# A change to a kernel

A Trainium2 kernel in raw Bass. Each change is traced through the code before it is run; then its result is given, and at the end why.

## The inputs

From the reference program:

~~~python
kernel_name = 'mk_adaln_ffn_d2_seqx_r4_6b02e6'
~~~

The reference program's inputs, by name, type and shape:

~~~text
x: float32 [32, 64, 512]
itok_B_0_7: int32 [32]
itok_Bx257_0_4111: int32 [32, 257]
itok_B_37_3939: int32 [32]
L0_cond_weights: float32 [8, 64, 64]
L0_ffn_gate_w: float32 [1408, 512]
L0_ffn_up_w: float32 [1408, 512]
L0_ffn_down_w: float32 [512, 1408]
L0_ffn_gate_s: float32 [1408]
L0_ffn_up_s: float32 [1408]
L0_ffn_down_s: float32 [512]
L1_cond_Wq: float32 [512, 512]
L1_cond_Wk: float32 [256, 512]
L1_cond_Wv: float32 [256, 512]
L1_cond_Wo: float32 [512, 512]
L1_cond_q_norm_scale: float32 [64]
L1_cond_k_norm_scale: float32 [64]
L1_cond_k_blocks: float32 [4112, 4, 16, 64]
L1_cond_v_blocks: float32 [4112, 4, 16, 64]
L1_ffn_gate_w: float32 [8, 512]
L1_ffn_W: float32 [512, 512]
L1_ffn_atoms: float32 [64, 4096]
L1_ffn_expert_atom_weights: float32 [8, 64]
L1_ffn_importance: float32 [8, 4096]
L1_ffn_mask_idx: int32 [4096]
~~~

## The kernel

This version passes the check below. Parts that the changes do not touch are left out, as marked.

~~~python
from contextlib import ExitStack
import numpy as np
import concourse.bass as bass
from concourse import mybir
F32 = mybir.dt.float32
F32R = mybir.dt.float32r
I32 = mybir.dt.int32
ALU = mybir.AluOpType
ACT = mybir.ActivationFunctionType
AX = mybir.AxisListType.X
P = 128
B, C, T = 32, 64, 512
TOK = B * C
KT = T // P
# ... lines 15 to 22 left out
H, G, HD = 8, 4, 64
HALF = HD // 2
NQK = H + G
BLOCK, WINDOW, NBLK = 16, 256, 257
POOL_ROWS = 16 * NBLK * BLOCK
KEYS = WINDOW + C
# ... lines 29 to 33 left out
SCALE = 256.0 ** -0.5
EPS = 1e-6
E, A, NS = 8, 64, 4096
# ... lines 37 to 40 left out
MASKED = -1.0e30
# ... lines 42 to 53 left out
def kernel_body(nc, x, kv_lens, subjects, tables, cond_w, gate_t, up_t, down_t, gate_s, up_s, down_s,
# ... lines 55 to 59 left out
    table_dram = nc.dram_tensor("table_dram", (TBL + P, E), F32, kind="Internal").ap()
    sbuf_map = [(nc.sbuf_base + 31) // 32 * 32]
    def place(name, shape, dt=F32):
        off = sbuf_map[0]
        sbuf_map[0] = off + (int(np.prod(shape[1:])) * 4 + 31) // 32 * 32
        return nc.alloc_sbuf_tensor_at(name, list(shape), dt, offset=off)
    with ExitStack() as ctx:
        def sem(name):
            return ctx.enter_context(nc.semaphore(name))
# ... lines 69 to 74 left out
        band = place("band", (P, KEYS))
        jrow = place("jrow", (P, KEYS))
        before = place("before", (P, E, E))
        route_w = place("route_w", (P, KT, E))
# ... lines 79 to 90 left out
        tot = place("tot", (P, SCH, E))
# ... lines 92 to 95 left out
        zero8 = place("zero8", (P, E))
        RCOLS = T // 4
        wexp = place("wexp", (P, RCOLS, E))
# ... lines 99 to 118 left out
        earlier = place("earlier", (P, SCH))
# ... lines 120 to 122 left out
        wt = place("wt", (P, SCH, E))
        sig = place("sig", (P, SCH, E))
        eaw = place("eaw", (E, A))
        eaw_s = place("eaw_s", (E, 4))
        eawT = place("eawT", (A, E))
# ... lines 128 to 136 left out
        jrow_i = place("jrow_i", (P, KEYS), I32)
        dist_i = place("dist_i", (P, KEYS), I32)
        dist = place("dist", (P, KEYS))
# ... lines 140 to 162 left out
        slot_val = place("slot_val", (P, E))
        slot_idx = place("slot_idx", (P, 1), I32)
        raw_at = sbuf_map[0]
        raw = place("raw", (P, 2, NQK * HD))
        sq = place("sq", (P, NQK * HD))
        q_out = place("q_out", (P, 2, T))
        kv_out = place("kv_out", (P, 2, T))
        layer0_end = sbuf_map[0]
        sbuf_map[0] = max(raw_at, prologue_end)
        oh = place("oh", (P, B, SLOTS))
        tb_f = place("tb_f", (P, B, SLOTS))
        tb_i = place("tb_i", (P, B, SLOTS), I32)
        kv_i = place("kv_i", (P, B), I32)
        kv_f = place("kv_f", (P, B))
        kvq_i = place("kvq_i", (P, B), I32)
        kvr_i = place("kvr_i", (P, B), I32)
        kvq = place("kvq", (P, B))
        kvr = place("kvr", (P, B))
        slot0 = place("slot0", (P, B))
        jcol_i = place("jcol_i", (P, NCH), I32)
        jcol = place("jcol", (P, NCH))
        posk_i = place("posk_i", (P, B, NCH), I32)
        slot_i = place("slot_i", (P, B, NCH), I32)
        off_i = place("off_i", (P, B, NCH), I32)
        rel = place("rel", (P, B, NCH))
        off_f = place("off_f", (P, B, NCH))
        kblk = place("kblk", (P, B, NCH))
        seg_rel = place("seg_rel", (P, B))
        seg_lo = place("seg_lo", (P, B, SEG))
        seg_hi = place("seg_hi", (P, B, SEG))
        seg_t = place("seg_t", (P, B, SEG))
        bbase_i = place("bbase_i", (P, B), I32)
        bbase = place("bbase", (P, B))
        io21_i = place("io21_i", (P, SLOTS), I32)
        io21 = place("io21", (P, SLOTS))
        index_end = sbuf_map[0]
# ... lines 199 to 205 stand in the diff
        kv_t = [[place(f"kv_t{u}{b}", (P, NCH, T)) for b in range(2)] for u in range(2)]
        idx_c = [place(f"idx_c{u}", (P, 2 * NCH), I32) for u in range(2)]
# ... lines 208 to 217 stand in the diff
        nmx = place("nmx", (P, 8))
        rsum = place("rsum", (P, 8))
        rinv = place("rinv", (P, 8))
        o_sb = place("o_sb", (P, 2, G * HD))
        oT = place("oT", (P, 2, 2, 2, C))
        yT_hi = place("yT_hi", (P, KT, P))
        yT_lo = place("yT_lo", (P, KT, P))
        lg = place("lg", (P, E))
        gtr = place("gtr", (P, E, E))
        eqr = place("eqr", (P, E, E))
        rt = place("rt", (P, 8, E))
        layer1_end = sbuf_map[0]
        assert max(index_end, layer0_end, layer1_end) <= nc.sbuf_usable_end, (
            index_end, layer0_end, layer1_end, nc.sbuf_usable_end)
        print("sbuf", index_end, prologue_end, layer0_end, layer1_end, nc.sbuf_usable_end)
        bank = [psum(f"bank{i}", [P, 2, T]) for i in range(4)]
        def bk(n):
            return bank[n // 2][:, n % 2, :]
        weights_loaded = sem("weights_loaded")
        ffn_loaded = [sem(f"ffn_loaded{k}") for k in range(3)]
        wexp_full = sem("wexp_full")
        table_init = sem("table_init")
        TABLE_INIT = 16 * (T // RCOLS * KT + 1)
        kv_loaded = sem("kv_loaded")
        consts_loaded = sem("consts_loaded")
        tables_loaded = [sem(f"tables_loaded{k}") for k in range(2)]
        iotas = sem("iotas")
        sparse_loaded = sem("sparse_loaded")
        p_dve = sem("p_dve")
        eaw_max = sem("eaw_max")
        eaw_exp = sem("eaw_exp")
        eaw_norm = sem("eaw_norm")
        eaw_T = sem("eaw_T")
        eaw_Tsb = sem("eaw_Tsb")
# ... lines 252 to 267 left out
        def load_blocks(eng, first, end, loaded):
            with eng.Fori(first, end) as b:
                q = eng.snap(eng.value_load(kv_i[0:1, bass.ds(b, 1)], min_val=0, max_val=(NBLK - 1) * BLOCK - C - 1) >> 4)
# ... lines 271 to 273 left out
        def load_x(eng, g):
            eng.dma_start(xc[:, :, :], x[bass.ds(g * GT, GT), :].rearrange("(k p) t -> p k t", p=P)).then_inc(xc_loaded, 16)
            for s in range(SPG):
                r = eng.value_load(subj[0:1, bass.ds(g * SPG + s, 1)], min_val=0, max_val=NSUB - 1)
                half = s % 2 * C
                eng.dma_start(cw[half:half + C, s // 2, half:half + C], cond_w[bass.ds(r, 1), :, :].rearrange("a c d -> (a c) d")).then_inc(cw_loaded, 16)
        with nc.Block() as block:
            @block.sync
            def _(sp):
# ... lines 283 to 285 left out
                for h in range(2):
                    with nc.allow_non_contiguous_dma(reason="32 lengths"):
                        sp.dma_start(kvt_i[h * C:(h + 1) * C, :], by_half[h:h + 1, :].to_broadcast([C, PAIRS])).then_inc(consts_loaded, 16)
# ... lines 289 to 302 left out
            def _(pool):
# ... lines 304 to 311 left out
                pool.iota(bbase_i[:, :], [[C, B]], base=1, channel_multiplier=0).then_inc(iotas, 1)
                pool.iota(jrow_i[:, :], [[1, KEYS]], base=0, channel_multiplier=0).then_inc(iotas, 1)
                pool.iota(dump_i[:, :], [[0, 1]], base=TBL, channel_multiplier=1).then_inc(iotas, 1)
                for h in range(2):
                    pool.wait_ge(iotas, 5 + 2 * h)
                    pool.iota(tpos_i[h * C:(h + 1) * C, :], [[0, 1]], base=0, channel_multiplier=1).then_inc(iotas, 1)
                    pool.iota(dist_i[h * C:(h + 1) * C, :], [[1, KEYS]], base=0, channel_multiplier=-1).then_inc(iotas, 1)
# ... lines 319 to 324 left out
                pool.affine_select(out=before[:, :, :], in_=before[:, :, :], compare_op=ALU.is_gt, fill=0.0,
                                   base=0, pattern=[[1, E], [-1, E]], channel_multiplier=0).then_inc(ident_ready, 1)
# ... lines 327 to 329 left out
            def _(act):
                act.dma_start(wT_sb[:, :, :], w_t.rearrange("(c p) r -> p c r", p=P)).then_inc(w_loaded, 16)
                act.wait_ge(sparse_loaded, 16 * 5)
                for w, (to, src) in enumerate(((gate_raw, gate_t), (up_raw, up_t), (down_raw, down_t))):
# ... lines 334 to 338 left out
                act.dma_start(route_w[:, :, :], route_t.rearrange("(k p) n -> p k n", p=P)).then_inc(weights_loaded, 16)
                act.activation(sig[:, :, :], sig[:, :, :], ACT.Sigmoid).then_inc(sig_ready, 1)
                act.wait_ge(eaw_max, 1)
                act.activation(eaw[:, :], eaw[:, :], ACT.Exp, bias=eaw_s[:, 1:2], accum_out=eaw_s[:, 2:3]).then_inc(eaw_exp, 1)
                for w, (to, loaded) in enumerate(((gate_w, gate_raw), (up_w, up_raw), (down_w, down_raw))):
                    act.wait_ge(bits_seen, w + 1)
                    act.activation(to[:, :, :], loaded[:, :, :], ACT.Copy)
# ... lines 346 to 350 left out
            def _(pe):
                pe.wait_ge(ident_ready, 6)
                pe.wait_ge(eaw_norm, 1)
                pe.transpose(bk(0)[0:A, 0:E], eaw[:, :], ident[0:E, 0:E]).then_inc(eaw_T, 1)
                pe.wait_ge(eaw_Tsb, 1)
                for s in range(SCH):
                    mm = pe.matmul(bk(1)[:, s * E:(s + 1) * E], atoms_sb[:, s, :], eawT[:, :], start=True, stop=True)
                mm.then_inc(delta_ps, 1)
                pe.wait_ge(wt_ready, 1)
                pe.wait_ge(eq_ready, 1)
                for s in range(SCH):
                    mm = pe.matmul(bk(2)[:, s * E:(s + 1) * E], mrow[:, s, :], wt[:, s, :], start=True, stop=True)
                mm.then_inc(tot_ps, 1)
# ... lines 364 to 366 left out
            def _(dve):
# ... lines 368 to 391 left out
                dve.tensor_scalar(band[:, :], band[:, :], -MASKED, MASKED, ALU.mult, ALU.add).then_inc(p_dve, 1)
# ... lines 393 to 413 left out
                dve.tensor_copy(eawT[:, :], bk(0)[0:A, 0:E]).then_inc(eaw_Tsb, 1)
# ... lines 415 to 435 left out
                dve.tensor_tensor(wt[:, :, :], bk(1)[:, 0:SCH * E].rearrange("p (s e) -> p s e", e=E), sig[:, :, :], ALU.mult).then_inc(wt_ready, 1)
                chunks = [w[:, :, :].rearrange("p k n -> p (k n)").bitcast(I32)[:, c * INTER:(c + 1) * INTER]
                          for w in (gate_raw, up_raw, down_raw) for c in range(KT)]
                for c, chunk in enumerate(chunks):
# ... lines 440 to 446 left out
                    if c % KT == KT - 1:
                        dve.sem_inc(bits_seen, 1)
# ... lines 449 to 461 left out
                dve.tensor_scalar(turns[:, :, :], turns[:, :, :], MAGIC, None, ALU.subtract).then_inc(p_dve, 1)
# ... lines 463 to 480 left out
                dve.tensor_copy(tot[:, :, :], bk(2)[:, 0:SCH * E].rearrange("p (s e) -> p s e", e=E)).then_inc(p_dve, 1)
# ... lines 482 to 524 left out
        with nc.Block() as block:
# ... lines 526 to 558 left out
            def _(pe):
                pe.wait_ge(weights_loaded, WEIGHTS)
                def project(g):
                    pe.wait_ge(xc_loaded, g * 16 + 16)
                    pe.wait_ge(cw_loaded, g * (16 * SPG) + 16 * SPG)
                    for k in range(KT):
                        for j in range(TPG):
                            mm = pe.matmul(bk(k)[:, j * P:(j + 1) * P], xc[:, j, k * P:(k + 1) * P], cw[:, j, :],
                                           start=True, stop=True)
                        mm.then_inc(proj_ps, 1)
                def all_groups(form):
                    gate, up, down_rows = (gate_w, up_w, down_w) if form == F32R else (gate_raw, up_raw, down_raw)
                    def group(g, last):
                        def gate_up(i):
# ... lines 573 to 578 left out
                            for w, half in ((gate, 0), (up, 1)):
                                for k in range(KT):
                                    for n, part in enumerate((hT_hi, hT_lo)):
                                        mm = pe.matmul(bk(2 * (i % 2) + half), w[:, k, i * P:(i + 1) * P],
                                                       part[:, k, :].bitcast(form), start=(k == 0 and n == 0), stop=(k == KT - 1 and n == 1))
                            mm.then_inc(gu_ps, 1)
                        def down(i):
# ... lines 586 to 588 left out
                            for j in range(TPG):
                                for n, part in enumerate((hdn_hi, hdn_lo)):
                                    mm = pe.matmul(bk(4 + j), part[:, i % 3, j * P:(j + 1) * P].bitcast(form),
                                                   down_rows[:, i, :], start=(i == 0 and n == 0), stop=(i == IT - 1 and n == 1))
                                if i == IT - 1 or j == TPG - 1:
                                    mm.then_inc(down_ps, 1)
                        def turn(j):
                            pe.wait_ge(res_ready, g * TPG + j + 1)
                            for k in range(KT):
                                mm = pe.transpose(bk(4 + j)[:, k * P:(k + 1) * P], x1[:, j, k * P:(k + 1) * P], ident[:, :])
                            mm.then_inc(x1T_ps, 1)
                        def qkv(j):
# ... lines 601 to 605 left out
                            for half in range(2):
                                for k in range(KT):
                                    mm = pe.matmul(bk(2 * (j % 2) + half), x1T[:, k, j * P:(j + 1) * P], wqkv[:, k, half * T:(half + 1) * T],
                                                   start=(k == 0), stop=(k == KT - 1))
                            mm.then_inc(qkv_ps, 1)
# ... lines 611 to 635 left out
            def _(act):
                act.sem_inc(x1T_ready, 1)
                act.sem_inc(qkv_copied, 2)
                def high_h(g, k):
                    act.wait_ge(proj_ps, g * KT + k + 1)
                    act.activation(hT_hi[:, k, :].bitcast(F32R), bk(k), ACT.Copy).then_inc(h_hi, 1)
                def group(g, last):
                    def high_hdn(i):
# ... lines 644 to 646 left out
                        act.activation(hdn_hi[:, i % 3, :].bitcast(F32R), hdn[:, i % 2, :], ACT.Copy).then_inc(hdn_hi_ready, 1)
                    for i in range(IT):
                        act.wait_ge(gu_ps, g * IT + i + 1)
                        act.activation(silu[:, i % 2, :], bk(2 * (i % 2)), ACT.Silu, scale=gs[:, i:i + 1]).then_inc(silu_ready, 1)
# ... lines 651 to 653 left out
                    def x1T_copy(j):
                        act.wait_ge(x1T_ps, g * TPG + j + 1)
                        act.activation(x1T[:, :, j * P:(j + 1) * P], bk(4 + j).rearrange("p (k n) -> p k n", n=P), ACT.Copy).then_inc(x1T_ready, 1)
                    def qkv_copy(j):
# ... lines 658 to 661 left out
                        act.activation(raw[:, j % 2, :], bank[j % 2][:, :, :].rearrange("p a n -> p (a n)")[:, 0:NQK * HD], ACT.Copy)
                        act.activation(kv_out[:, j % 2, G * HD:], bk(2 * (j % 2) + 1)[:, G * HD:], ACT.Copy).then_inc(qkv_copied, 1)
# ... lines 664 to 687 left out
            def _(dve):
                dve.sem_inc(qk_ready, 2)
                for s in x1_stored + q_stored + kv_stored:
                    dve.sem_inc(s, 16)
# ... lines 692 to 703 left out
                def slot_places():
                    istep(dve.tensor_scalar(slot0[:, :], kvq[:, :], float(WINDOW // BLOCK), 0.0, ALU.subtract, ALU.max),
# ... lines 706 to 713 left out
                    istep(dve.tensor_tensor(rel[:, :, :], rel[:, :, :], slot0[:, :].unsqueeze(2).to_broadcast([P, B, NCH]), ALU.subtract))
# ... lines 715 to 717 left out
                def segment(i):
                    istep(dve.scalar_tensor_tensor(out=seg_rel[:, :], in0=kvq[:, :], scalar=float(i), in1=slot0[:, :],
                                                   op0=ALU.add, op1=ALU.subtract),
# ... lines 721 to 723 left out
                def segment_rows():
                    istep(dve.tensor_scalar(seg_t[:, :, :], seg_t[:, :, :], 0.0, None, ALU.max),
                          dve.tensor_scalar(seg_hi[:, :, :], seg_hi[:, :, :], float(C), None, ALU.min),
                          dve.tensor_scalar(seg_start[:, :, :], seg_start[:, :, :], float(BLOCK), None, ALU.mult))
                    number = bbase[:, :].unsqueeze(2).to_broadcast([P, B, SEG])
                    istep(dve.tensor_tensor(seg_lo[:, :, :], seg_t[:, :, :], number, ALU.add),
                          dve.tensor_tensor(seg_len[:, :, :], seg_hi[:, :, :], seg_t[:, :, :], ALU.subtract),
                          dve.tensor_tensor(seg_start[:, :, 0], seg_start[:, :, 0], kvr[:, :], ALU.add))
                    istep(dve.scalar_tensor_tensor(out=seg_key[:, :, :], in0=seg_lo[:, :, :], scalar=KEY, in1=seg_start[:, :, :],
                                                   op0=ALU.add, op1=ALU.subtract))
# ... lines 734 to 744 left out
                def low_h(g, k):
                    dve.wait_ge(h_hi, g * KT + k + 1)
                    dve.tensor_tensor(hT_lo[:, k, :].bitcast(F32R), bk(k), hT_hi[:, k, :], ALU.subtract).then_inc(h_ready, 1)
                def group(g, last, first=False):
                    n = Count()
                    def owners(c):
# ... lines 751 to 756 left out
                        dve.tensor_tensor(own_v[:, :, :], addr.unsqueeze(2).to_broadcast(full), wide(seg_start), ALU.subtract).then_inc(d0, 1)
# ... lines 758 to 763 left out
                        dve.sem_inc(own_gate, 1)
# ... lines 765 to 769 left out
                    def own_rows():
# ... lines 771 to 779 left out
                        dve.tensor_tensor(found[:, :], found[:, :], owned[:, :], ALU.subtract).then_inc(d0, 1)
# ... lines 781 to 783 left out
                    def low_hdn(i):
                        dve.wait_ge(hdn_hi_ready, g * IT + i + 1)
                        dve.tensor_tensor(hdn_lo[:, i % 3, :].bitcast(F32R), hdn[:, i % 2, :], hdn_hi[:, i % 3, :],
                                          ALU.subtract).then_inc(hdn_split, 1)
# ... lines 788 to 810 left out
                    def rotate(j):
# ... lines 812 to 830 left out
                        for part, (first, second, op) in enumerate(((x_lo, x_hi, ALU.subtract), (x_hi, x_lo, ALU.add))):
# ... lines 832 to 843 left out
                        dve.sem_inc(qk_ready, 1)
# ... lines 845 to 859 left out
                    if first:
                        dve.sem_inc(d0, OWN_STEPS)
# ... lines 862 to 865 left out
                    group(g, False)
                group(GROUPS - 1, True)
            @block.gpsimd
            def _(pool):
                Q = T // RCOLS
                for c in range(KT):
                    for h in range(Q):
                        if Q * c + h >= 1:
                            pool.wait_ge(table_init, 16 * (Q * c + h))
                        part = wT_sb[:, c, h * RCOLS:(h + 1) * RCOLS]
                        pool.tensor_copy(wexp[:, :, :], part.unsqueeze(2).to_broadcast([P, RCOLS, E])).then_inc(wexp_full, 1)
                        pool.wait_ge(wexp_full, Q * c + h + 1)
                        pool.dma_start(table_dram[c * P * T:(c + 1) * P * T, :].rearrange("(p h r) e -> p h (r e)", p=P, h=Q)[:, h, :],
                                       wexp[:, :, :].rearrange("p r e -> p (r e)")).then_inc(table_init, 16)
                pool.dma_start(table_dram[TBL:TBL + P, :], zero8[:, :]).then_inc(table_init, 16)
                pool.wait_ge(table_init, TABLE_INIT)
                with pool.Fori(0, SCH) as s:
                    pool.tensor_copy(slot_idx[:, :], table_idx[:, bass.ds(s, 1)]).then_inc(slot_ready, 1)
                    pool.tensor_copy(slot_val[:, :], tot[:, bass.ds(s, 1), :].rearrange("p a e -> p (a e)")).then_inc(slot_ready, 1)
                    pool.wait_ge(slot_ready, s * 2 + 2)
                    pool.sem_inc(slot_taken, 1)
                    pool.indirect_dma_start(table_dram, bass.IndirectOffsetOnAxis(slot_idx[:, 0:1], 0), slot_val[:, :], None,
                                            compute_op=ALU.add).then_inc(entry_added, 16)
                    pool.wait_ge(entry_added, s * 16 + 16)
        if dbg == 1:
            return locals()
        wo_loaded = sem("wo_loaded")
        piece_loaded = [sem(f"piece_loaded{r}") for r in range(2)]
        piece_hi = sem("piece_hi")
        experts_ready = sem("experts_ready")
        idx_copied = sem("idx_copied")
        idx_taken = sem("idx_taken")
        kv_gathered = [sem(f"kv_gathered{u}") for u in range(2)]
        q_loaded = [sem(f"q_loaded{u}") for u in range(2)]
# ... lines 900 to 908 stand in the diff
        sm_ready = sem("sm_ready")
        nmx_ready = sem("nmx_ready")
        prob_ready = sem("prob_ready")
        pT_ps = sem("pT_ps")
        pT_ready = sem("pT_ready")
        o_ps = sem("o_ps")
        o_ready = sem("o_ready")
        oT_ps = sem("oT_ps")
        oT_ready = sem("oT_ready")
        yT_ps = sem("yT_ps")
        yT_ready = sem("yT_ready")
        lg_ps = sem("lg_ps")
        lg_read = sem("lg_read")
        lg_negmax = sem("lg_negmax")
        lg_exp = sem("lg_exp")
        rw_ready = sem("rw_ready")
        mix_ps = sem("mix_ps")
        mix_done = sem("mix_done")
        mask_step = sem("mask_step")
        rinv_step = sem("rinv_step")
        route_step = sem("route_step")
        ROUTE_STEPS = 11
        GATHERS = 16 * (4 + 2 * NCH)
        def each_pair(eng, pair):
            pair(0, 0, None, (1, 1, 0))
            with eng.Fori(0, PAIRS // 2 - 1) as i:
                pair(i * 2 + 1, 1, i * 2, (i * 2 + 2, 0, i + 1))
                pair(i * 2 + 2, 0, i * 2 + 1, (i * 2 + 3, 1, i + 1))
            pair(PAIRS - 1, 1, PAIRS - 2, None)
        with nc.Block() as block:
            @block.sync
            def _(sp):
                sp.dma_start(wo[:, :, :], wo_t.rearrange("(k p) n -> p k n", p=P)).then_inc(wo_loaded, 16)
                sp.dma_start(q_t[:, 0, :], q_dram[0:P, :]).then_inc(q_loaded[0], 16)
                for k in range(KT):
                    for r in range(PIECES):
                        if k * PIECES + r >= 2:
                            sp.wait_ge(experts_ready, k * PIECES + r - 1)
                        sp.dma_start(stage[:, r % 2, :, :], table_dram[k * P * T:(k + 1) * P * T, :].rearrange(
                            "(p r) e -> p r e", p=P)[:, r * PIECE:(r + 1) * PIECE, :]).then_inc(piece_loaded[r % 2], 16)
                sp.dma_start(acc[:, 0, :], x1_dram[0:P, :]).then_inc(acc_loaded[0], 16)
                sp.dma_start(q_t[:, 1, :], q_dram[P:2 * P, :]).then_inc(q_loaded[1], 16)
                sp.dma_start(acc[:, 1, :], x1_dram[P:2 * P, :]).then_inc(acc_loaded[1], 16)
                with sp.Fori(1, PAIRS // 2) as i:
                    for u in range(2):
                        sp.wait_ge(qT_ps, i * 2 + (u + 1))
                        sp.dma_start(q_t[:, u, :], q_dram[bass.ds(i * (2 * P) + u * P, P), :]).then_inc(q_loaded[u], 16)
                        sp.wait_ge(out_stored[u], i * 16 + 16)
                        sp.dma_start(acc[:, u, :], x1_dram[bass.ds(i * (2 * P) + u * P, P), :]).then_inc(acc_loaded[u], 16)
            @block.gpsimd
            def _(pool):
                with pool.Fori(0, PAIRS // 2) as i:
                    for u in range(2):
                        cols = bass.ds(i * (4 * NCH) + u * (2 * NCH), 2 * NCH)
                        pool.tensor_copy(idx_c[u][:, :], own_cache[:, cols]).then_inc(idx_copied, 1)
                        pool.tensor_copy(idx_n[u][:, :], own_new[:, cols]).then_inc(idx_copied, 1)
                        pool.wait_ge(idx_copied, i * 4 + (2 * u + 2))
                        pool.sem_inc(idx_taken, 1)
                        pool.wait_ge(o_ps, i * 4 + (2 * u + 2))
                        pool.sem_inc(idx_taken, 1)
                        for b in range(2):
                            for c in range(2):
                                pool.indirect_dma_start(kv_t[u][b][:, c, :], None, kv_cache,
                                                        bass.IndirectOffsetOnAxis(idx_c[u][:, b * NCH + c:b * NCH + c + 1], 0),
                                                        bounds_check=POOL_ROWS - 1, oob_is_err=False).then_inc(kv_gathered[u], 16)
                        pool.wait_ge(kv_gathered[u], i * GATHERS + 16 * 4)
                        pool.sem_inc(idx_taken, 1)
                        for b in range(2):
                            for c, rows in enumerate(KCH):
                                pool.indirect_dma_start(kv_t[u][b][0:rows, c, :], None, kv_dram,
                                                        bass.IndirectOffsetOnAxis(idx_n[u][0:rows, b * NCH + c:b * NCH + c + 1], 0),
                                                        bounds_check=TOK - 1, oob_is_err=False).then_inc(kv_gathered[u], 16)
                        pool.wait_ge(kv_gathered[u], i * GATHERS + GATHERS)
                        pool.sem_inc(idx_taken, 1)
            @block.tensor
# ... lines 984 to 989 stand in the diff
                        for n, (y, w) in enumerate(((yT_hi, experts_hi), (yT_hi, experts_lo), (yT_lo, experts_hi))):
                            mm = pe.matmul(bk(5 + 2 * (e % 2)), y[:, k, :].bitcast(F32R), w[:, k, e, :].bitcast(F32R),
                                           start=(k == 0 and n == 0), stop=(k == KT - 1 and n == 2))
                    mm.then_inc(mix_ps, 1)
                def turn_k(pr, b):
                    p, u, use = pr
                    for gp in range(2):
                        for c, rows in enumerate(KCH):
                            mm = pe.transpose(bk(5 + 2 * gp)[:, c * P:c * P + rows], kv_t[u][b][0:rows, c, gp * P:(gp + 1) * P],
                                              ident[0:rows, 0:rows])
                    mm.then_inc(kT_ps, 1)
                def turn_q(pr):
                    p, u, use = pr
                    pe.wait_ge(q_loaded[u], use * 16 + 16)
                    for k in range(KT):
                        mm = pe.transpose(bk(6)[:, k * P:(k + 1) * P], q_t[:, u, k * P:(k + 1) * P], ident[:, :])
                    mm.then_inc(qT_ps, 1)
                def pair(p, u, mix, nxt):
                    def score(s):
                        b, gp, g = s // 4, s // 2 % 2, s % 2
                        rows = slice(g * HD, (g + 1) * HD)
                        if s == 0:
# ... lines 1012 to 1026 stand in the diff
                        if mix is not None:
                            mix_expert(mix, s)
                        pe.wait_ge(pT_ready, p * 8 + (s + 1))
                        b, g = s // 4, s % 4
                        for c, rows in enumerate(KCH):
                            mm = pe.matmul(bk(2 if b else 6)[:, g * HD:(g + 1) * HD], pT[0:rows, s % 2, c, :],
                                           kv_t[u][b][0:rows, c, (G + g) * HD:(G + g + 1) * HD], start=(c == 0), stop=(c == NCH - 1))
                        if g == 3:
                            mm.then_inc(o_ps, 1)
                    if nxt is not None:
                        pe.wait_ge(kv_gathered[nxt[1]], nxt[2] * GATHERS + GATHERS)
                        if mix is not None:
                            pe.wait_ge(mix_done, mix * E + (E + 2))
                        turn_k(nxt, 0)
                    pe.wait_ge(o_ready, p * 2 + 2)
                    for b in range(2):
                        for gp in range(2):
                            at = (2 * b + gp) * P
                            mm = pe.transpose(bk(3)[:, at:at + P], o_sb[:, b, gp * P:(gp + 1) * P], ident[:, :])
                    mm.then_inc(oT_ps, 1)
                    if nxt is not None:
                        turn_q(nxt)
                    if mix is None:
# ... lines 1050 to 1067 stand in the diff
                pe.wait_ge(kv_gathered[0], GATHERS)
                turn_k((0, 0, 0), 0)
                turn_q((0, 0, 0))
                pe.wait_ge(kT_ready, 2)
                turn_k((0, 0, 0), 1)
                each_pair(pe, pair)
                for e in range(E):
                    mix_expert(PAIRS - 1, e)
            @block.scalar
            def _(act):
                for s in out_stored:
                    act.sem_inc(s, 16)
                def store(m, u):
                    act.wait_ge(mix_done, m * E + (E + 2))
# ... lines 1082 to 1109 stand in the diff
                                               stage[:, r % 2, :, :].rearrange("p r e -> p e r"), ACT.Copy).then_inc(piece_hi, 1)
                    if nxt is not None:
                        kT_copy(nxt[0], 0)
                    act.wait_ge(oT_ps, p + 1)
# ... lines 1114 to 1123 stand in the diff
                qT_copy(0)
                kT_copy(0, 1)
                each_pair(act, pair)
                route_exp(PAIRS - 1)
                store(PAIRS - 1, 1)
                for s in out_stored:
                    act.wait_ge(s, 16 * (PAIRS // 2) + 16)
            @block.vector
            def _(dve):
                dve.sem_inc(sm_ready, 2)
                dve.sem_inc(mix_done, 2)
                dve.sem_inc(lg_read, 1)
                def mix_add(m, u, e):
                    dve.wait_ge(mix_ps, m * E + (e + 1))
                    dve.wait_ge(mix_done, m * E + (e + 2))
# ... lines 1139 to 1146 stand in the diff
                    dve.wait_ge(mask_step, p * 4 + (2 * b + 1))
                    dve.scalar_tensor_tensor(out=mask[:, b, :], in0=mask[:, b, :], scalar=MASKED, in1=band[:, :],
                                             op0=ALU.mult, op1=ALU.add).then_inc(mask_step, 1)
                def clip(p):
                    dve.wait_ge(lg_ps, p + 1)
                    dve.tensor_scalar(lg[:, :], bk(4)[:, 0:E], 50.0, -50.0, ALU.min, ALU.max).then_inc(lg_read, 1)
                def route(p):
                    n = Count()
                    def step(ins):
                        ins.then_inc(route_step, 1)
                        dve.wait_ge(route_step, p * ROUTE_STEPS + n.next())
                    dve.wait_ge(lg_read, p + 2)
                    step(dve.tensor_reduce(rt[:, 0, 0:1], lg[:, :], AX, ALU.max))
                    dve.tensor_scalar(rt[:, 1, 0:1], rt[:, 0, 0:1], -1.0, None, ALU.mult).then_inc(lg_negmax, 1)
                    other = lg[:, :].unsqueeze(1).to_broadcast([P, E, E])
                    own = lg[:, :].unsqueeze(2).to_broadcast([P, E, E])
                    step(dve.tensor_tensor(gtr[:, :, :], other, own, ALU.is_gt))
                    step(dve.tensor_tensor(eqr[:, :, :], other, own, ALU.is_equal))
                    step(dve.tensor_tensor(eqr[:, :, :], eqr[:, :, :], before[:, :, :], ALU.mult))
                    step(dve.tensor_tensor(gtr[:, :, :], gtr[:, :, :], eqr[:, :, :], ALU.add))
                    step(dve.tensor_reduce(rt[:, 3, :], gtr[:, :, :], AX, ALU.add))
                    step(dve.tensor_scalar(rt[:, 3, :], rt[:, 3, :], 2.0, None, ALU.is_lt))
                    dve.wait_ge(lg_exp, p + 1)
                    step(dve.tensor_tensor(rt[:, 4, :], rt[:, 3, :], rt[:, 2, :], ALU.mult))
                    step(dve.tensor_reduce(rt[:, 5, 0:1], rt[:, 4, :], AX, ALU.add))
                    step(dve.reciprocal(rt[:, 5, 1:2], rt[:, 5, 0:1]))
# ... lines 1173 to 1179 stand in the diff
                        dve.tensor_tensor(experts_lo[:, k, :, at].bitcast(F32R), stage[:, r % 2, :, :].rearrange("p r e -> p e r"),
                                          experts_hi[:, k, :, at], ALU.subtract).then_inc(experts_ready, 1)
                def pair(p, u, mix, nxt):
                    def finish(s):
                        b = s // 4
                        if mix is not None:
                            if s == 0:
                                dve.wait_ge(acc_loaded[1 - u], (mix - (1 - u)) * 8 + 16)
                            mix_add(mix, 1 - u, s)
                        if s % 4 == 3:
                            dve.wait_ge(o_ps, p * 2 + (b + 5))
                            dve.reciprocal(rinv[:, 4 * b:4 * b + 4], rsum[:, 4 * b:4 * b + 4]).then_inc(rinv_step, 1)
                            dve.wait_ge(rinv_step, p * 2 + (b + 1))
                            dve.tensor_tensor(o_sb[:, b, :].rearrange("p (g d) -> p g d", g=G),
                                              bk(2 if b else 6)[:, 0:G * HD].rearrange("p (g d) -> p g d", g=G),
                                              rinv[:, 4 * b:4 * b + 4].unsqueeze(2).to_broadcast([P, G, HD]), ALU.mult).then_inc(o_ready, 1)
# ... lines 1196 to 1204 stand in the diff
                        if s == 0 and mix is not None:
                            route(mix)
                        if s >= 1:
                            finish(s - 1)
                        if s >= 1 and mix is None:
                            low_parts(s - 1)
                        if s == 5 and nxt is not None:
                            make_mask(nxt[0], 0)
                    if nxt is not None:
                        make_mask(nxt[0], 1)
                    finish(7)
                    if mix is None:
# ... lines 1217 to 1232 stand in the diff
                dve.wait_ge(acc_loaded[1], 16 * (PAIRS // 2))
                for e in range(E):
                    mix_add(PAIRS - 1, 1, e)
def _arrays(inputs):
    i = {k: np.asarray(v) for k, v in inputs.items()}
    heads = [(2 * gp + g) * 2 + h2 for gp in range(2) for h2 in range(2) for g in range(2)]
    wq = i["L1_cond_Wq"].reshape(H, HD, T)[heads].reshape(H * HD, T)
    wo = i["L1_cond_Wo"].reshape(T, H, HD)[:, heads].reshape(T, H * HD)
    kc, vc = (i[f"L1_cond_{n}_blocks"].transpose(0, 2, 1, 3).reshape(POOL_ROWS, G * HD) for n in "kv")
    half = np.arange(HALF, dtype=np.float32) / np.float32(HALF)
    return {
        "x": i["x"].reshape(TOK, T),
        "kv_lens": i["itok_B_37_3939"],
        "subjects": i["itok_B_0_7"].reshape(1, B),
        "tables": i["itok_Bx257_0_4111"].reshape(B * NBLK),
        "cond_w": i["L0_cond_weights"],
        "gate_t": i["L0_ffn_gate_w"].T,
        "up_t": i["L0_ffn_up_w"].T,
        "down_t": i["L0_ffn_down_w"].T,
        "gate_s": i["L0_ffn_gate_s"].reshape(IT, P).T,
        "up_s": i["L0_ffn_up_s"].reshape(IT, P).T,
        "down_s": i["L0_ffn_down_s"].reshape(1, T),
        "wqkv_t": np.concatenate([wq, i["L1_cond_Wk"], i["L1_cond_Wv"]]).T,
        "wo_t": wo.T,
        "q_norm": i["L1_cond_q_norm_scale"].reshape(1, HD),
        "k_norm": i["L1_cond_k_norm_scale"].reshape(1, HD),
        "kv_cache": np.concatenate([kc, vc], axis=1),
        "inv_freq": (np.float32(1.0) / np.float32(10000.0) ** half).reshape(1, HALF),
        "route_t": i["L1_ffn_gate_w"].T,
        "w_t": i["L1_ffn_W"].T,
        "atoms": i["L1_ffn_atoms"].reshape(A, P, SCH).transpose(0, 2, 1),
        "expert_atom": i["L1_ffn_expert_atom_weights"],
        "importance": i["L1_ffn_importance"].T.reshape(P, SCH, E),
        "mask_col": i["L1_ffn_mask_idx"].reshape(P, SCH),
        "mask_row": i["L1_ffn_mask_idx"].reshape(P, SCH).T,
    }
def kernel(**inputs):
# ... lines 1270 to 1282 left out
    return r.results[0]["out_dram"].reshape(B, C, T)
~~~

## The check

Each version is built for the chip and then run in the instruction-level simulator with its race detector on. The run must end, and the outputs must be finite and agree with the reference within bounds. A version can fail by a data race, a semaphore race, a deadlock, NaN or inf, wrong values, a read of memory that it has not written, or a refusal by the build. The simulator fills memory that was never written with NaN and refuses most reads of bytes that still belong to an earlier tile.

## Change 1, to the kernel above

~~~diff
--- before.py
+++ after.py
@@ -199,7 +199,7 @@
         sbuf_map[0] = keep_at
         experts_hi = place("experts_hi", (P, KT, E, T))
         experts_lo = place("experts_lo", (P, KT, E, T))
-        PIECE = T // 4
+        PIECE = T // 8
         PIECES = T // PIECE
         stage = place("stage", (P, 2, PIECE, E))
         wo = place("wo", (P, KT, T))
@@ -208,10 +208,13 @@
         idx_n = [place(f"idx_n{u}", (P, 2 * NCH), I32) for u in range(2)]
         q_t = place("q_t", (P, 2, T))
         acc = place("acc", (P, 2, T))
-        qT = place("qT", (P, 2, 2, 2, C))
-        kT = place("kT", (P, 2, 2, KEYS))
+        qT_hi = place("qT_hi", (P, 2, 2, 2, C), F32R)
+        qT_lo = place("qT_lo", (P, 2, 2, 2, C), F32R)
+        kT_hi = place("kT_hi", (P, 2, 2, KEYS), F32R)
+        kT_lo = place("kT_lo", (P, 2, 2, KEYS), F32R)
+        route_hi = place("route_hi", (P, KT, E), F32R)
+        route_lo = place("route_lo", (P, KT, E), F32R)
         mask = place("mask", (P, 2, KEYS))
-        sm = place("sm", (P, 2, KEYS))
         prob = place("prob", (P, 2, KEYS))
         pT = place("pT", (P, 2, NCH, P))
         mx = place("mx", (P, 8))
@@ -900,9 +903,12 @@
         acc_loaded = [sem(f"acc_loaded{u}") for u in range(2)]
         out_stored = [sem(f"out_stored{u}") for u in range(2)]
         kT_ps = sem("kT_ps")
+        kT_hi_ready = sem("kT_hi_ready")
         kT_ready = sem("kT_ready")
         qT_ps = sem("qT_ps")
+        qT_hi_ready = sem("qT_hi_ready")
         qT_ready = sem("qT_ready")
+        route_split = sem("route_split")
         mask_ready = sem("mask_ready")
         score_ps = sem("score_ps")
         score_taken = sem("score_taken")
@@ -984,6 +990,7 @@
             def _(pe):
                 pe.sem_inc(o_ps, 4)
                 pe.sem_inc(qT_ps, 2)
+                pe.sem_inc(pT_ps, 2)
                 def mix_expert(m, e):
                     pe.wait_ge(mix_done, m * E + (e + 1))
                     for k in range(KT):
@@ -1012,15 +1019,17 @@
                             pe.wait_ge(qT_ready, p * 2 + 2)
                             pe.wait_ge(kT_ready, p * 4 + 4)
                         pe.wait_ge(sm_ready, p * 8 + (s + 1))
-                        pe.matmul(bk(s % 2)[:, 0:KEYS], qT[rows, gp, b, :, :].rearrange("p h t -> p (h t)"), kT[rows, b, gp, :],
-                                  start=True, stop=True).then_inc(score_ps, 1)
+                        for n, (q, k) in enumerate(((qT_hi, kT_hi), (qT_hi, kT_lo), (qT_lo, kT_hi))):
+                            mm = pe.matmul(bk(s % 2)[:, 0:KEYS], q[rows, gp, b, :, :].rearrange("p h t -> p (h t)"), k[rows, b, gp, :],
+                                           start=(n == 0), stop=(n == 2))
+                        mm.then_inc(score_ps, 1)
                     score(0)
                     for s in range(8):
                         if s < 7:
                             score(s + 1)
                         if s == 0:
                             pe.wait_ge(lg_read, p + 1)
-                        pe.wait_ge(prob_ready, p * 8 + (s + 3))
+                        pe.wait_ge(prob_ready, p * 8 + (s + 1))
                         for c, rows in enumerate(KCH):
                             mm = pe.transpose(bk(4)[0:rows, c * P:(c + 1) * P], prob[:, s % 2, c * P:c * P + rows], ident[:, :])
                         mm.then_inc(pT_ps, 1)
@@ -1050,18 +1059,21 @@
                         pe.wait_ge(wo_loaded, 16)
                     pe.wait_ge(oT_ready, p + 1)
                     for d in range(KT):
+                        if d == KT // 2 and nxt is not None:
+                            pe.wait_ge(kT_ready, p * 4 + 6)
+                            turn_k(nxt, 1)
                         for k in range(KT):
                             mm = pe.matmul(bk(2)[:, d * P:(d + 1) * P], wo[:, k, d * P:(d + 1) * P],
                                            oT[:, :, k // 2, k % 2, :], start=(k == 0), stop=(k == KT - 1))
                     mm.then_inc(yT_ps, 1)
-                    if nxt is not None:
-                        pe.wait_ge(kT_ready, p * 4 + 6)
-                        turn_k(nxt, 1)
-                    for half, y in enumerate((yT_hi, yT_lo)):
-                        pe.wait_ge(yT_ready, p * 2 + (half + 1))
+                    if mix is None:
+                        pe.wait_ge(route_split, 2)
+                    for n, (y, r) in enumerate(((yT_hi, route_hi), (yT_hi, route_lo), (yT_lo, route_hi))):
+                        if n != 1:
+                            pe.wait_ge(yT_ready, p * 2 + (1 if n == 0 else 2))
                         for k in range(KT):
-                            mm = pe.matmul(bk(4)[:, 0:E], y[:, k, :], route_w[:, k, :],
-                                           start=(half == 0 and k == 0), stop=(half == 1 and k == KT - 1))
+                            mm = pe.matmul(bk(4)[:, 0:E], y[:, k, :].bitcast(F32R), r[:, k, :],
+                                           start=(n == 0 and k == 0), stop=(n == 2 and k == KT - 1))
                     mm.then_inc(lg_ps, 1)
                     if mix is None:
                         pe.wait_ge(experts_ready, KT * PIECES)
@@ -1082,28 +1094,29 @@
                     act.dma_start(out[bass.ds(m * P, P), :], acc[:, u, :]).then_inc(out_stored[u], 16)
                 def kT_copy(p, b):
                     act.wait_ge(kT_ps, p * 2 + (b + 1))
-                    act.activation(kT[:, b, 0, :], bk(5)[:, 0:KEYS], ACT.Copy).then_inc(kT_ready, 1)
+                    for gp in range(2):
+                        act.activation(kT_hi[:, b, gp, :], bk(5 + 2 * gp)[:, 0:KEYS], ACT.Copy).then_inc(kT_hi_ready, 1)
                 def qT_copy(p):
                     act.wait_ge(qT_ps, p + 3)
                     for gp in range(2):
-                        act.activation(qT[:, gp, :, :, :].rearrange("p b h t -> p h b t"),
+                        act.activation(qT_hi[:, gp, :, :, :].rearrange("p b h t -> p h b t"),
                                        bk(6)[:, gp * T // 2:(gp + 1) * T // 2].rearrange("p (h b t) -> p h b t", h=2, b=2),
-                                       ACT.Copy).then_inc(qT_ready, 1)
+                                       ACT.Copy).then_inc(qT_hi_ready, 1)
                 def route_exp(p):
                     act.wait_ge(lg_negmax, p + 1)
                     act.activation(rt[:, 2, :], lg[:, :], ACT.Exp, bias=rt[:, 1, 0:1]).then_inc(lg_exp, 1)
                 def pair(p, u, mix, nxt):
                     for s in range(8):
                         act.wait_ge(nmx_ready, p * 8 + (s + 1))
-                        act.activation(prob[:, s % 2, :], sm[:, s % 2, :], ACT.Exp, bias=nmx[:, s:s + 1], scale=SCALE,
+                        act.activation(prob[:, s % 2, :], prob[:, s % 2, :], ACT.Exp, bias=nmx[:, s:s + 1], scale=SCALE,
                                        accum_out=rsum[:, s:s + 1]).then_inc(prob_ready, 1)
                         if s == 0 and mix is not None:
                             route_exp(mix)
-                        act.wait_ge(pT_ps, p * 8 + (s + 1))
+                        act.wait_ge(pT_ps, p * 8 + (s + 3))
                         act.activation(pT[:, s % 2, 0:2, :], bk(4)[:, 0:2 * P].rearrange("p (c t) -> p c t", c=2), ACT.Copy)
                         act.activation(pT[0:C, s % 2, 2, :], bk(4)[0:C, 2 * P:3 * P], ACT.Copy).then_inc(pT_ready, 1)
                         if mix is None:
-                            for piece in (2 * s, 2 * s + 1):
+                            for piece in range(4 * s, 4 * s + 4):
                                 k, r = piece // PIECES, piece % PIECES
                                 act.wait_ge(piece_loaded[piece % 2], piece // 2 * 16 + 16)
                                 act.activation(experts_hi[:, k, :, r * PIECE:(r + 1) * PIECE].bitcast(F32R),
@@ -1114,10 +1127,10 @@
                     act.activation(oT[:, :, :, :, :].rearrange("p b g h t -> p (b g h t)"), bk(3), ACT.Copy).then_inc(oT_ready, 1)
                     if nxt is not None:
                         qT_copy(nxt[0])
+                    if nxt is not None:
+                        kT_copy(nxt[0], 1)
                     act.wait_ge(yT_ps, p + 1)
                     act.activation(yT_hi[:, :, :].bitcast(F32R), bk(2).rearrange("p (k n) -> p k n", n=P), ACT.Copy).then_inc(yT_ready, 1)
-                    if nxt is not None:
-                        kT_copy(nxt[0], 1)
                     if mix is not None:
                         store(mix, 1 - u)
                 kT_copy(0, 0)
@@ -1139,8 +1152,17 @@
                     dve.scalar_tensor_tensor(out=acc[:, u, :], in0=bk(5 + 2 * (e % 2)), scalar=rt[:, 6, e:e + 1], in1=acc[:, u, :],
                                              op0=ALU.mult, op1=ALU.add).then_inc(mix_done, 1)
                 def kT_copy(p, b):
-                    dve.wait_ge(kT_ps, p * 2 + (b + 1))
-                    dve.tensor_copy(kT[:, b, 1, :], bk(7)[:, 0:KEYS]).then_inc(kT_ready, 1)
+                    for gp in range(2):
+                        dve.wait_ge(kT_hi_ready, p * 4 + (2 * b + gp + 1))
+                        dve.tensor_tensor(kT_lo[:, b, gp, :], bk(5 + 2 * gp)[:, 0:KEYS], kT_hi[:, b, gp, :].bitcast(F32),
+                                          ALU.subtract).then_inc(kT_ready, 1)
+                def qT_copy(p):
+                    dve.wait_ge(qT_hi_ready, p * 2 + 2)
+                    for gp in range(2):
+                        dve.tensor_tensor(qT_lo[:, gp, :, :, :].rearrange("p b h t -> p h b t"),
+                                          bk(6)[:, gp * T // 2:(gp + 1) * T // 2].rearrange("p (h b t) -> p h b t", h=2, b=2),
+                                          qT_hi[:, gp, :, :, :].rearrange("p b h t -> p h b t").bitcast(F32),
+                                          ALU.subtract).then_inc(qT_ready, 1)
                 def make_mask(p, b):
                     first = thr[:, bass.ds(p * 2 + b, 1)].to_broadcast([P, KEYS])
                     dve.tensor_tensor(mask[:, b, :], jrow[:, :], first, ALU.is_lt).then_inc(mask_step, 1)
@@ -1173,7 +1195,7 @@
                     step(dve.tensor_scalar(rt[:, 6, :], rt[:, 4, :], rt[:, 5, 1:2], None, ALU.mult))
                     assert n.n == ROUTE_STEPS, n.n
                 def low_parts(s):
-                    for piece in (2 * s, 2 * s + 1):
+                    for piece in range(4 * s, 4 * s + 4):
                         k, r = piece // PIECES, piece % PIECES
                         dve.wait_ge(piece_hi, piece + 1)
                         at = slice(r * PIECE, (r + 1) * PIECE)
@@ -1196,9 +1218,9 @@
                     dve.wait_ge(mask_step, p * 4 + 4)
                     for s in range(8):
                         dve.wait_ge(score_ps, p * 8 + (s + 1))
-                        dve.wait_ge(prob_ready, p * 8 + (s + 1))
+                        dve.wait_ge(pT_ps, p * 8 + (s + 1))
                         dve.sem_inc(score_taken, 1)
-                        dve.tensor_tensor_reduce(sm[:, s % 2, :], bk(s % 2)[:, 0:KEYS], mask[:, s // 4, :], 1.0, MASKED,
+                        dve.tensor_tensor_reduce(prob[:, s % 2, :], bk(s % 2)[:, 0:KEYS], mask[:, s // 4, :], 1.0, MASKED,
                                                  ALU.add, ALU.max, mx[:, s:s + 1]).then_inc(sm_ready, 1)
                         dve.wait_ge(sm_ready, p * 8 + (s + 3))
                         dve.tensor_scalar(nmx[:, s:s + 1], mx[:, s:s + 1], -SCALE, None, ALU.mult).then_inc(nmx_ready, 1)
@@ -1217,16 +1239,19 @@
                         low_parts(7)
                     if nxt is not None:
                         kT_copy(nxt[0], 0)
+                        qT_copy(nxt[0])
+                        kT_copy(nxt[0], 1)
                     dve.wait_ge(yT_ready, p * 2 + 1)
                     dve.tensor_tensor(yT_lo[:, :, :].bitcast(F32R), bk(2).rearrange("p (k n) -> p k n", n=P), yT_hi[:, :, :],
                                       ALU.subtract).then_inc(yT_ready, 1)
-                    if nxt is not None:
-                        kT_copy(nxt[0], 1)
                     clip(p)
-                dve.sem_inc(prob_ready, 2)
+                dve.tensor_copy(route_hi[:, :, :], route_w[:, :, :]).then_inc(route_split, 1)
+                dve.wait_ge(route_split, 1)
+                dve.tensor_tensor(route_lo[:, :, :], route_w[:, :, :], route_hi[:, :, :].bitcast(F32), ALU.subtract).then_inc(route_split, 1)
                 make_mask(0, 0)
                 make_mask(0, 1)
                 kT_copy(0, 0)
+                qT_copy(0)
                 kT_copy(0, 1)
                 each_pair(dve, pair)
                 route(PAIRS - 1)
~~~

### Trace

1. Hunks in order.
- `PIECE = T // 8`: 64 rows, `PIECES` = 8, 32 pieces in all; `stage` halves.
- `qT`, `kT` and `sm` go. F32R tiles `qT_hi/lo`, `kT_hi/lo` and `route_hi/lo` come.
- Semaphores `kT_hi_ready`, `qT_hi_ready` and `route_split` are new; PE adds 2 to `pT_ps` at the start.
- `score` is three F32R matmuls into `bk(s % 2)`. PE's `prob_ready` wait drops from s+3 to s+1.
- `turn_k(nxt, 1)` moves between d=1 and d=2 of the yT matmuls. Routing becomes three F32R products in `bk(4)`.
- ACT writes the hi parts, does the exp in place on `prob`, waits `pT_ps` at s+3, takes four pieces per s, and does `kT_copy(nxt, 1)` before yT.
- DVE writes the lo parts, gates the score sum on `pT_ps`, takes four pieces per s, does q and k before yT, and splits `route_w`. Its `sem_inc(prob_ready, 2)` goes.

2. Space. `stage` -4096 B, q +2048, k +5120, route +256, `sm` -2560: net +768 B. The printed layer-1 tiles come to about 208160 B above `keep_at`, whose lines are left out. Against roughly 208 KiB (212992 B) that leaves about 4.8 KB for what lies below, including `band` and `jrow` 2560 B, `before` 256, `route_w` 128, the index tables and `ident`. The fit is tight, and neither `keep_at` nor `sbuf_usable_end` is printed, so the total cannot be closed.

3. `pT_ps` and the reuse of `prob`. After the transposes of (p, s) the value is 2 + 8p + s + 1. ACT waits 8p+s+3, which is exactly those transposes. DVE waits 8p+s+1, the transposes of s-2: s=0 and s=1 of pair 0 pass on the initial 2; s=2 needs 3, the transposes of s=0, which read `prob[0]`. At p=1, s=0 the wait is 9, which is pair 0's s=6. So `prob[:, s % 2]` is rewritten only after its reader. ACT's exp of s-2 is ordered too, since those transposes waited for `prob_ready`.

4. `prob_ready`. The initial 2 is removed and PE waits 8p+s+1, the exp of (p, s). The only other waiter, the old DVE wait, is replaced. The in-place exp waits for `nmx_ready`, which DVE issues after `sm_ready` 8p+s+3, so the reduce output has landed. Is `nmx[:, s]` overwritten while ACT still reads it? At the next pair the `pT_ps` gate already covers the previous pair's exp of s. Closed.

5. Can the new DVE gate deadlock? DVE at s=2 needs the transposes of 0. PE issues score(1), waits for exp 0 and transposes 0, and only afterwards reaches score(2). score(1) needs `sm_ready` 8p+2, met beforehand. DVE's gate at s=1 needs only the previous pair. No cycle. `mix_expert(mix, 2)` needs `mix_add` 0, done in DVE's s=1 iteration, which does not depend on it.

6. Pieces. SP waits `experts_ready` n-1 for piece n, so the lo part of n-2 is done before `stage[n % 2]` is reused. Since 8 is even, r%2 equals piece%2, and `piece // 2 * 16 + 16` matches the per-slot loads. Does ACT at s now hang? Piece 4s+2 needs the lo of piece 4s, issued by DVE's `low_parts(s)` in iteration s+1. That iteration needs score(s+1), which PE issues at the start of its iteration s, and the transposes of s-1. For s=3 it also needs `o_ps`, hence `pT_ready` of s=3, incremented before ACT's piece loop. For s=7, `finish(7)` needs only the pT copy, also before the loop. No step waits for exp s+1. The final value, 32, equals `KT * PIECES`.

7. Key copies. `kT_hi_ready` rises by 2 per b; DVE waits 4p+2b+gp+1, reading bank 5 after ACT has read it, while ACT may be on bank 7. `kT_ready` now gets 2 per b from DVE alone, 4 per pair as the waits 2, 4p+4 and 4p+6 expect. Prologue: `turn_k(0,0)`, `turn_q`, wait 2, `turn_k(0,1)`; ACT and DVE follow with k0, q, k1. The transposes fill columns 0 to 319, so nothing unwritten is copied.

8. Query copies. DVE waits `qT_hi_ready` 2p+2, so both ACT reads of bank 6 are complete. The next PE write to bank 6 is the value product, after score(0) has waited `qT_ready` 2p+2 from DVE. Overwriting the old q and k hi tiles: ACT has seen the transposes of s=7, and the Trainium skill's TensorE page says MATMULs complete in program order, so all scores have finished. DVE's lo writes follow `o_ps`.

9. Pair end. PE at d=2 waits `kT_ready` 4p+6, from DVE's `kT_copy(nxt,0)`, fed by ACT's copy before `oT`. PE then does `turn_k(nxt,1)`; ACT's `kT_copy(nxt,1)` gets it and then waits `yT_ps`; DVE takes q, k1, then yT. The chain runs forward. `turn_q` precedes yT on PE. The last pair has `nxt` None and skips all of it.
Do the inserted transposes break bank 2? They write banks 5 and 7, and each d group in bank 2 is closed before the next starts; the PSUM page ties the clearing to the bank written.
Mix on banks 5 and 7 in the next pair comes after score(0)'s `kT_ready` wait.

10. Routing. `route_hi` is written, waited for at 1, then subtracted to make 2; PE waits 2 in pair 0, the only pair with `mix is None`. `route_w` was loaded in an earlier block, and PE's `WEIGHTS` wait stands in the second. yT_hi is awaited at 2p+1 for n=0, yT_lo at 2p+2 for n=2. Bank 4 has one start and one stop. Bank 2 is reused after `yT_lo` is awaited.

11. Operand legality. Both sides of every new matmul are F32R, and each was written under that type by ACT or DVE: `yT_hi`, `yT_lo` through `.bitcast(F32R)`, the new tiles by declaration. DVE takes at most one PSUM input per subtract and reads the hi tile as F32. Moving widths are 320 and 8, output within one bank. Score rows start at 0 or 64 on both operands. The Trainium skill does not state an F32R width rule. The 4-D query views match, h=2, b=2, t=64.

12. Values. Dropping lo·lo in scores and routing leaves an error near the square of the F32R rounding, as in the existing expert product. Could a near-tie flip the top-2 choice? Possible, but unlikely.

13. Weighing. Every count and bank hand-over closes. The riskiest new access is DVE's write into `prob[:, s % 2]`, closed by `dve.wait_ge(pT_ps, p * 8 + (s + 1))`. What remains open is the 768 B of growth against an unprinted limit, and a small precision risk in routing. The forecast is a pass.

Verdict before the run: it passes the check (chance of passing: 80 in 100).

### Result

The version passed the check.

## Why change 1 passed

A near version failed with a data race:

~~~text
PsumBankConflict: PSUM bank conflict (core 0): DVE READ(bank3) and the earlier Activation READ(bank3) both use PSUM bank 6, partitions 0-31, and nothing orders them: the earlier instruction is Activation instruction #204 and engine DVE is only synchronized with Activation instructions through #203.
Prior Instruction I-5518 : ACT Activation out=[dt.float32r@qT_hi_177_set+256:[[512, 128], [64, 2], [128, 2], [1, 64]]] in=[dt.float32@bank3_set+256:[[1024, 128], [1, 256]], 0, 1, 0] func=ActivationFunctionType.Copy  update:S[qT_hi_ready]++1
[cut]
~~~

From that version to this one:

~~~diff
--- before.py
+++ after.py
@@ -1158,6 +1158,6 @@
                                           ALU.subtract).then_inc(kT_ready, 1)
                 def qT_copy(p):
+                    dve.wait_ge(qT_hi_ready, p * 2 + 2)
                     for gp in range(2):
-                        dve.wait_ge(qT_hi_ready, p * 2 + (gp + 1))
                         dve.tensor_tensor(qT_lo[:, gp, :, :, :].rearrange("p b h t -> p h b t"),
                                           bk(6)[:, gp * T // 2:(gp + 1) * T // 2].rearrange("p (h b t) -> p h b t", h=2, b=2),
~~~

The fragile spot is bank 6 when the transposed queries are split. ACT copies both halves, `bk(6)[:, gp * T // 2:(gp + 1) * T // 2]`, into `qT_hi`, and DVE reads the same bank to form `qT_lo`. The single `dve.wait_ge(qT_hi_ready, p * 2 + 2)` before DVE's loop holds its first read until both ACT copies have completed.

The near version waited `p * 2 + (gp + 1)` inside the loop. After ACT's first copy, DVE could read columns 0 to 255 while ACT still read columns 256 to 511. The data dependency was met, but the bank was shared. The message fits: the earlier instruction is the ACT copy to `qT_hi` reading `bank3_set+256`, and DVE is synchronized only through the ACT instruction before it. DVE's operand is not printed, so its gp=0 read is likely.

The rule stands in the message and on the PSUM skill page: two engines on one bank and quadrant conflict, reads against reads and disjoint columns included.

The key split may keep its wait per `gp`, because `bk(5 + 2 * gp)` puts the halves in banks 5 and 7. The next PE write to bank 6 after a query split comes after `score(0)` waits `qT_ready` at `p * 2 + 2`, which DVE alone now raises.

On a chip. No chip run of this version is shown, and a pass in the simulator leaves that open.

The trace in hindsight. The forecast was right. Step 8 decided it: DVE waits `qT_hi_ready` 2p+2, "so both ACT reads of bank 6 are complete", the exact condition the near version lacked. Step 7 rightly found that the key copies may overlap on banks 5 and 7. The recounts hold: 768 B net growth, 208160 B of layer-1 tiles, 32 pieces, and `pT_ps` at 9 for pair 0's s=6. The result settles the two open doubts for this check: space (step 2, which rested on the left-out `keep_at` and the limit) and precision in routing (step 12, a guess). Step 10's claim that `route_w` was loaded before DVE reads it also leans on left-out lines. Step 13 named the `prob` reuse as riskiest; that access is closed, while the near failure lay in the bank 6 hand-over.

To carry over. When a PSUM copy is split into a high part on ACT and a low part on DVE, check the banks of the pieces: a wait per piece is enough if the pieces lie in different banks (or quadrants); if they share one, DVE's and ACT's reads of it must also be ordered, here by DVE waiting for ACT's last read of that bank.
